# State-space part: order of the next chunk's decay work and the current chunk's state update on the GpSimd and TensorE streams

A Trainium2 kernel in raw Bass, reviewed for correctness before it was run.

## The reference

~~~python
import numpy as np
import jax
import jax.numpy as jnp
def _softmax(x, axis=-1):
    return jax.nn.softmax(x, axis=axis)
def _gelu(x):
    return jax.nn.gelu(x, approximate=True)
def _silu(x):
    return jax.nn.silu(x)
def _sigmoid(x):
    return jax.nn.sigmoid(x)
def _layernorm(x, axis=-1, eps=1e-05):
    m = jnp.mean(x, axis=axis, keepdims=True)
    v = jnp.var(x, axis=axis, keepdims=True)
    return (x - m) / jnp.sqrt(v + eps)
def _scatter_add(tgt, idx, src, axis=0):
    return tgt.at[idx].add(src)
def _segment_sum(src, seg, n):
    return jax.ops.segment_sum(src, seg, n)
kernel_name = 'mk_macaron_d1_jaxref_r4_d84acc'
def setup_inputs(seed: int=0):
    np.random.seed(seed)
    _w = jnp.asarray
    def _L0_attn_setup():
        import jax, jax.numpy as jnp
        import numpy as np
        D_MODEL = 512
        D_STATE = 64
        D_CONV = 4
        HEADDIM = 64
        NHEADS = D_MODEL // HEADDIM
        D_IN_PROJ = 2 * D_MODEL + 2 * D_STATE + NHEADS
        CONV_DIM = D_MODEL + 2 * D_STATE
        B = 2
        L = 256
        def _mamba_fwd(u, W_in, conv_w, conv_b, W_out, A_log, D_param, dt_bias):
            Bb, Ll, _ = u.shape
            proj = u @ W_in.T
            z, x, B_toks, C_toks, dt_toks = jnp.split(proj, [D_MODEL, 2 * D_MODEL, 2 * D_MODEL + D_STATE, 2 * D_MODEL + 2 * D_STATE], axis=-1)
            xBC = jnp.concatenate([x, B_toks, C_toks], axis=-1).transpose(0, 2, 1)
            xBC = jax.lax.conv_general_dilated(xBC, conv_w, window_strides=(1,), padding=[(D_CONV - 1, 0)], feature_group_count=CONV_DIM) + conv_b[None, :, None]
            xBC = jax.nn.silu(xBC.transpose(0, 2, 1))
            x, B_toks, C_toks = jnp.split(xBC, [D_MODEL, D_MODEL + D_STATE], axis=-1)
            A = -jnp.exp(A_log)
            dt = jax.nn.softplus(dt_toks + dt_bias)
            dA = jnp.exp(dt * A)
            xh = x.reshape(Bb, Ll, NHEADS, HEADDIM)
            def step(S, inp):
                dA_t, dt_t, B_t, C_t, x_t = inp
                S = S * dA_t[:, :, None, None] + jnp.einsum('bh,bn,bhp->bhpn', dt_t, B_t, x_t)
                y_t = jnp.einsum('bhpn,bn->bhp', S, C_t)
                return (S, y_t)
            S0 = jnp.zeros((Bb, NHEADS, HEADDIM, D_STATE), u.dtype)
            xs = (dA.transpose(1, 0, 2), dt.transpose(1, 0, 2), B_toks.transpose(1, 0, 2), C_toks.transpose(1, 0, 2), xh.transpose(1, 0, 2, 3))
            _, ys = jax.lax.scan(step, S0, xs)
            y = ys.transpose(1, 0, 2, 3) + D_param[None, None, :, None] * xh
            y = y * jax.nn.silu(z.reshape(Bb, Ll, NHEADS, HEADDIM))
            return y.reshape(Bb, Ll, D_MODEL) @ W_out.T
        key = jax.random.key(seed)
        ks = jax.random.split(key, 8)
        u = jax.random.normal(ks[0], (B, L, D_MODEL), jnp.float32)
        W_in = jax.random.normal(ks[1], (D_IN_PROJ, D_MODEL), jnp.float32) * 0.02
        conv_w = jax.random.normal(ks[2], (CONV_DIM, 1, D_CONV), jnp.float32) * 0.2
        conv_b = jnp.zeros((CONV_DIM,), jnp.float32)
        W_out = jax.random.normal(ks[3], (D_MODEL, D_MODEL), jnp.float32) * 0.02
        A_log = jnp.log(jax.random.uniform(ks[4], (NHEADS,), jnp.float32, 1.0, 16.0))
        D_param = jnp.ones((NHEADS,), jnp.float32)
        dt = jnp.exp(jax.random.uniform(ks[5], (NHEADS,), jnp.float32) * (np.float32(np.log(0.1)) - np.float32(np.log(0.001))) + np.float32(np.log(0.001)))
        dt = jnp.clip(dt, 0.0001)
        dt_bias = dt + jnp.log(-jnp.expm1(-dt))
        return dict(u=u, W_in=W_in, conv_w=conv_w, conv_b=conv_b, W_out=W_out, A_log=A_log, D_param=D_param, dt_bias=dt_bias)
    _L0_attn_in = _L0_attn_setup()
    def _L0_ffn_setup():
        import jax, jax.numpy as jnp
        import numpy as np
        D_MODEL = 512
        D_EXPERT = 2048
        EPS = 1e-08
        def ternary_quant(w):
            scale = jnp.mean(jnp.abs(w)) + EPS
            q = jnp.clip(jnp.round(w / scale), -1.0, 1.0) * scale
            return w + jax.lax.stop_gradient(q - w)
        key = jax.random.key(seed)
        k_x, k_up, k_gate, k_down = jax.random.split(key, 4)
        std_in = 1.0 / np.sqrt(D_MODEL)
        std_exp = 1.0 / np.sqrt(D_EXPERT)
        return {'x': jax.random.normal(k_x, (4, 512, D_MODEL), dtype=jnp.float32), 'W_up': jax.random.normal(k_up, (D_EXPERT, D_MODEL), dtype=jnp.float32) * std_in, 'W_gate': jax.random.normal(k_gate, (D_EXPERT, D_MODEL), dtype=jnp.float32) * std_in, 'W_down': jax.random.normal(k_down, (D_MODEL, D_EXPERT), dtype=jnp.float32) * std_exp}
    _L0_ffn_in = _L0_ffn_setup()
    _d = {'L0_attn_u': _L0_attn_in['u'], 'L0_attn_W_in': _L0_attn_in['W_in'], 'L0_attn_conv_w': _L0_attn_in['conv_w'], 'L0_attn_conv_b': _L0_attn_in['conv_b'], 'L0_attn_W_out': _L0_attn_in['W_out'], 'L0_attn_A_log': _L0_attn_in['A_log'], 'L0_attn_D_param': _L0_attn_in['D_param'], 'L0_attn_dt_bias': _L0_attn_in['dt_bias'], 'L0_ffn_W_up': _L0_ffn_in['W_up'], 'L0_ffn_W_gate': _L0_ffn_in['W_gate'], 'L0_ffn_W_down': _L0_ffn_in['W_down']}
    _x0 = _d['L0_attn_u']
    _d['L0_attn_u'] = jax.random.normal(jax.random.fold_in(jax.random.key(seed), 1), (2, 2048, 512), dtype=_x0.dtype)
    del _x0
    return _d
def reference(L0_attn_u, L0_attn_W_in, L0_attn_conv_w, L0_attn_conv_b, L0_attn_W_out, L0_attn_A_log, L0_attn_D_param, L0_attn_dt_bias, L0_ffn_W_up, L0_ffn_W_gate, L0_ffn_W_down):
    def _L0_attn_ref(u, W_in, conv_w, conv_b, W_out, A_log, D_param, dt_bias):
        import jax, jax.numpy as jnp
        import numpy as np
        D_MODEL = 512
        D_STATE = 64
        D_CONV = 4
        HEADDIM = 64
        NHEADS = D_MODEL // HEADDIM
        D_IN_PROJ = 2 * D_MODEL + 2 * D_STATE + NHEADS
        CONV_DIM = D_MODEL + 2 * D_STATE
        B = 2
        L = 256
        def _mamba_fwd(u, W_in, conv_w, conv_b, W_out, A_log, D_param, dt_bias):
            Bb, Ll, _ = u.shape
            proj = u @ W_in.T
            z, x, B_toks, C_toks, dt_toks = jnp.split(proj, [D_MODEL, 2 * D_MODEL, 2 * D_MODEL + D_STATE, 2 * D_MODEL + 2 * D_STATE], axis=-1)
            xBC = jnp.concatenate([x, B_toks, C_toks], axis=-1).transpose(0, 2, 1)
            xBC = jax.lax.conv_general_dilated(xBC, conv_w, window_strides=(1,), padding=[(D_CONV - 1, 0)], feature_group_count=CONV_DIM) + conv_b[None, :, None]
            xBC = jax.nn.silu(xBC.transpose(0, 2, 1))
            x, B_toks, C_toks = jnp.split(xBC, [D_MODEL, D_MODEL + D_STATE], axis=-1)
            A = -jnp.exp(A_log)
            dt = jax.nn.softplus(dt_toks + dt_bias)
            dA = jnp.exp(dt * A)
            xh = x.reshape(Bb, Ll, NHEADS, HEADDIM)
            def step(S, inp):
                dA_t, dt_t, B_t, C_t, x_t = inp
                S = S * dA_t[:, :, None, None] + jnp.einsum('bh,bn,bhp->bhpn', dt_t, B_t, x_t)
                y_t = jnp.einsum('bhpn,bn->bhp', S, C_t)
                return (S, y_t)
            S0 = jnp.zeros((Bb, NHEADS, HEADDIM, D_STATE), u.dtype)
            xs = (dA.transpose(1, 0, 2), dt.transpose(1, 0, 2), B_toks.transpose(1, 0, 2), C_toks.transpose(1, 0, 2), xh.transpose(1, 0, 2, 3))
            _, ys = jax.lax.scan(step, S0, xs)
            y = ys.transpose(1, 0, 2, 3) + D_param[None, None, :, None] * xh
            y = y * jax.nn.silu(z.reshape(Bb, Ll, NHEADS, HEADDIM))
            return y.reshape(Bb, Ll, D_MODEL) @ W_out.T
        return _mamba_fwd(u, W_in, conv_w, conv_b, W_out, A_log, D_param, dt_bias)
    def _L0_ffn_ref(x, W_up, W_gate, W_down):
        import jax, jax.numpy as jnp
        import numpy as np
        D_MODEL = 512
        D_EXPERT = 2048
        EPS = 1e-08
        def ternary_quant(w):
            scale = jnp.mean(jnp.abs(w)) + EPS
            q = jnp.clip(jnp.round(w / scale), -1.0, 1.0) * scale
            return w + jax.lax.stop_gradient(q - w)
        wu = ternary_quant(W_up)
        wg = ternary_quant(W_gate)
        wd = ternary_quant(W_down)
        up = jnp.einsum('bsd,ed->bse', x, wu)
        gate = jnp.einsum('bsd,ed->bse', x, wg)
        hidden = jax.nn.silu(up) * gate
        return jnp.einsum('bse,de->bsd', hidden, wd)
    x = L0_attn_u
    x = x + 0.5 * _L0_ffn_ref(_layernorm(x, axis=-1), L0_ffn_W_up, L0_ffn_W_gate, L0_ffn_W_down)
    x = x + _L0_attn_ref(_layernorm(x, axis=-1), L0_attn_W_in, L0_attn_conv_w, L0_attn_conv_b, L0_attn_W_out, L0_attn_A_log, L0_attn_D_param, L0_attn_dt_bias)
    x = x + 0.5 * _L0_ffn_ref(_layernorm(x, axis=-1), L0_ffn_W_up, L0_ffn_W_gate, L0_ffn_W_down)
    return x
_drawn_inputs = setup_inputs
def setup_inputs(seed=0):
    import zlib
    import numpy as np
    out = dict(_drawn_inputs(seed))
    spreads = {'L0_attn_conv_b': (0.0, 0.8), 'L0_attn_D_param': (1.0, 0.6)}
    factors = {'L0_attn_W_in': 3.683,
     'L0_attn_conv_w': 3.815,
     'L0_attn_W_out': 3.333,
     'L0_attn_A_log': 8.0,
     'L0_attn_dt_bias': 8.0}
    for name, (base, spread) in spreads.items():
        noise = np.random.default_rng([zlib.crc32(name.encode()), seed]).standard_normal(out[name].shape)
        drawn = base * np.exp(spread * noise) if base else spread * noise
        out[name] = jnp.asarray(drawn.astype(out[name].dtype))
    for name, factor in factors.items():
        out[name] = (out[name] * factor).astype(out[name].dtype)
    return out
~~~

## The kernel before

This version passed the check below.

Parts that the change does not touch are left out, as marked.

~~~python
from contextlib import ExitStack
import concourse.bass as bass
from concourse import mybir
F32 = mybir.dt.float32
F16 = mybir.dt.float16
F8 = mybir.dt.float8e4
ALU = mybir.AluOpType
ACT = mybir.ActivationFunctionType
AX = mybir.AxisListType
P = 128
B, L, D, E = 2, 2048, 512, 2048
H, N, HD = 8, 64, 64
KD, KE = D // P, E // P
TG = 512
CH = TG // P
NG = B * L // TG
GB = NG // B
NCONV = (D + 2 * N) // P
TAPS = 4
DTW = 32
W_IN = 2 * D + 2 * N + H
LN_EPS, Q_EPS = 1e-5, 1e-8
XS = 2.0 ** 9
HS = 2.0 ** -5
HT, HE, HK = TG // 2, D // 2, KE // 2
AS = 2.0 ** 7
A_MIN = -200.0
def macaron_kernel(nc, u, w_up, w_gate, w_down, w_in, w_out, conv_w, conv_b, head_par, out):
    top = ExitStack()
    def sb(ctx, name, shape, dt=F32):
        return ctx.enter_context(nc.sbuf_tensor(name, shape, dt))
    def ps(ctx, name, shape, dt=F32):
        return ctx.enter_context(nc.psum_tensor(name, shape, dt))
    def sem(ctx, name):
        return ctx.enter_context(nc.semaphore(name))
    def sems(ctx, name, n):
        return [sem(ctx, f"{name}{i}") for i in range(n)]
    with top:
# ... lines 39 to 71 left out
        N_LATE = len(late_loads)
# ... lines 73 to 82 left out
        def ffn_part(tag, first):
            ctx = ExitStack()
            with ctx:
# ... lines 86 to 98 left out
                NC = 1
# ... lines 100 to 178 left out
                TERNARY = ([(0, 0, 0, P), (0, 2, 0, P), (0, 0, P, 256), (0, 2, P, 256), (0, 0, 256, 512)]
# ... lines 180 to 183 left out
                N_TERN, T_EARLY, T_AFTER = len(TERNARY), 9, (1, 1, 1, 1, 1, 1, 1, 2, 1, 1, 2, 2, 2, 2, 0, 0)
                OWN = range(5)
                PARTIAL = (8, 5, 4)
                SILU_AT, HALF_AT = 5, (2, 9, 12)
                AT_DOWN = [n for n, (w, *_) in enumerate(TERNARY) if w == 2]
                SIGNED = [n for n in range(N_TERN) if n not in OWN]
# ... lines 190 to 194 left out
                def piece(n):
                    w, q, e0, e1 = TERNARY[n]
                    src = raw_q(w, q).rearrange("p (k e) -> p k e", k=4)[:, :, e0:e1]
                    if w < 2:
                        dst = (wu, wg)[w][:, :, q * 512 + e0:q * 512 + e1]
                    elif (q // 2, e0) == (0, HE):
                        dst = b12[:, 4 * q:4 * q + 4, :]
                    else:
# ... lines 203 to 220 left out
                PRODUCT = dict(P1=(0, 1, ((0, 0), (0, 1), (1, 0), (1, 1))), P2=(1, 0, ((0, 0),)), P3=(2, 6, ((0, 1),)),
                               P4=(3, 2, ((1, 0),)), P5=(4, 3, ((0, 1), (1, 1))), P6=(5, 4, ((0, 1), (1, 0), (1, 1))),
                               P7=(6, 5, ((1, 0), (1, 1))))
                ORDER = ("P2", "P1", "P3", "P5", "P7", "P6", "P4")
                T_ORDER = ("P5", "P7", "P6", "P4")
                STEPS = [sum(len(PRODUCT[name][2]) for name in ORDER[:j + 1]) for j in range(7)]
# ... lines 227 to 232 left out
                BANK = (0, 1, 2, 0, 1, 0, 1)
# ... lines 234 to 240 left out
                def product_at(g, name, p):
                    if name in ("P1", "P5", "P2") and p:
                        name, p = name + "n", p - 1
                    if p == 0:
                        n = ("P1", "P1n", "P5", "P6", "P2", "P7", "P3", "P5n", "P4", "P2n").index(name)
                    elif p < HK - 1:
                        n = 3 + 7 * p + ("P6", "P1n", "P7", "P3", "P5n", "P4", "P2n").index(name)
                    else:
# ... lines 249 to 255 left out
                def pair_sums_start(eng, ops, g, p):
# ... lines 257 to 259 left out
                    if g >= NC:
                        eng.wait_ge(hlo_done[p % 2], after(HK // 2 * g + p // 2))
                        if p == 0:
                            eng.wait_ge(hlo_done[1], after(HK // 2 * g))
                    elif p:
                        eng.wait_ge(hlo_done[(p - 1) % 2], after(HK // 2 * g + (p - 1) // 2 + 1))
                    else:
# ... lines 267 to 279 left out
                with nc.Block() as block:
                    @block.sync
                    def _(sp):
# ... lines 283 to 297 left out
                        def store(g):
                            sp.wait_ge(res_done, res_at(g, STEPS[-1]))
                            if first or g:
                                sp.dma_start(out_p[g], of_group(g)).then_inc(x_out, 16)
                            else:
# ... lines 303 to 330 left out
                        for g in range(NG):
                            if NC <= g + 1 < NG:
                                turn_sums(g + 1)
                            if first and g + 1 == NG - 1:
                                sp.wait_ge(st_turned, 32 * (NG - NC))
                                sp.wait_ge(t_done, 16)
                                for dst, src in late_loads:
                                    sp.dma_start(dst, src[:, :]).then_inc(late_in, 16)
                            if first or g < NG - 1:
                                store(g)
                            else:
# ... lines 342 to 344 left out
                            if g + 3 < NG:
                                load(g + 3, u_p if first else out_p)
                            elif first and g + 3 == NG:
                                load_next(NG)
                        if not first:
# ... lines 350 to 447 left out
                    def _(act):
# ... lines 449 to 462 left out
                        def sign(n):
                            w, m, src, dst = piece(n)
                            j = sign_at(n)
                            if j == 0:
                                for i in range(2):
                                    act.wait_ge(xlo_done[i], after(1))
                            elif j == 1:
                                act.wait_ge(sil_done, after(4))
                            else:
# ... lines 472 to 618 left out
                    def _(dve):
# ... lines 620 to 641 left out
                        def rows_start(g, c):
                            n = 2 * (g - NC) + c
                            dve.wait_ge(rstd_done, after(g + 1))
                            if n:
                                dve.wait_ge(rh_done, after(3 * n))
                                dve.wait_ge(rl_done, after(n))
                            elif first:
                                dve.wait_ge(tern_done, N_TERN)
                            normal(g, c, tr_ps[0][:, :]).then_inc(ln_step, 1)
# ... lines 651 to 693 left out
                        STEPS_OF = dict(P2=((rows_start, 0),), P1=((rows_sums, 0),), P5=((rows_low, 0), (rows_start, 1)),
                                        P7=((rows_sums, 1),), P6=((rows_low, 1),))
                        def add_products(g, ln):
                            for name in ORDER:
                                add_product(g, name)
                                if ln == NG and name == "P2":
                                    normalize(NG, xn)
                                elif ln is not None and ln < NG:
                                    for do, c in STEPS_OF.get(name, ()):
                                        do(ln, c)
# ... lines 704 to 898 left out
                    def _(pe):
# ... lines 900 to 932 left out
                        def product(g, name, m, p0=0, p1=HK):
# ... lines 934 to 953 left out
                            for p in range(p0, p1):
                                for part in (hhi, hlo):
                                    last = nc.tensor.matmul(at, part[:, p, kind, m * P:(m + 1) * P], wd[:, weight, p, :],
                                                            start=(p == 0 and part is hhi and (m == 0 or name != "P3")),
                                                            stop=(p == HK - 1 and part is hlo), skip_group_check=(name == "P3"))
                            if m == 1 and p1 == HK:
# ... lines 960 to 1012 left out
                        SEVEN = dict(P1=(wu[:, 0:2, :], 0), P2=(wu[:, 2:4, :], 1), P3=(ws[:, 3, :, :], 4), P4=(wg[:, 2:4, :], 6),
# ... lines 1014 to 1052 left out
                        def seven(g):
                            FILL = 5
# ... lines 1055 to 1059 left out
                            for p in range(HK):
                                p6(g, p)
                                if p == 0:
                                    p2(g, 0)
                                elif p < HK - 1:
                                    p1(g, p + 1)
                                else:
# ... lines 1067 to 1122 left out
        def ssm_part():
            ctx = ExitStack()
            with ctx:
# ... lines 1126 to 1206 left out
                y1_done = sem(ctx, "s_y1_done")
                y4_done = sem(ctx, "s_y4_done")
                s1_done = sem(ctx, "s_s1_done")
                s2_done = sem(ctx, "s_s2_done")
                res_done = sem(ctx, "s_res_done")
                dx_done = sem(ctx, "s_dx_done")
                dtxe_done = sem(ctx, "s_dtxe_done")
                first_dta_done = sem(ctx, "s_first_dta_done")
                first_dt_done = sem(ctx, "s_first_dt_done")
                first_dec_done = sem(ctx, "s_first_dec_done")
                set_done = sem(ctx, "s_set_done")
                a_exp_done = sem(ctx, "s_a_exp_done")
                chan_done = sem(ctx, "s_chan_done")
                a_neg_done = sem(ctx, "s_a_neg_done")
                done_before = ((stat_done, CH), (mv_done, 1), (var_done, 1), (rstd_done, 1), (xn_done, 1), (tr_done, KD),
                               *zip(wide_free, (KD // 2 + 2, KD // 2 + 1)))
                N_SET = 9
                W_TR, W_BC, W_DTA, W_DT, W_ALL = (0, 1, 2, 3), 4, 5, 6, 16
                CONV = (4, 0, 1, 2, 3)
                FIRST, LAST, BEHIND = (0, 0), (GB - 1, 1), (GB, 0)
                def w_conv(f, i):
                    return ((W_BC, 7, 8, 9, 10) if f is LAST else (7, 9, 10, 12, 14) if f is FIRST else (W_BC, 7, 8, 10, 13))[i]
                def w_z(f, i):
                    return ((11, 13, 14, 15) if f is LAST else (8, 11, 13, 15) if f is FIRST else (9, 11, 14, 15))[i]
                def w_dec(f):
                    return 12
                SP_STEPS, SP_HALF = 17, 9
                def order(g):
                    return 2 * g[0] + g[1]
                def follower(g):
                    return (g[0], 1) if g[1] == 0 else (g[0] + 1, 0)
                def tile(g, c):
                    return c if g is BEHIND else GB * CH * g[1] + CH * g[0] + c
                def wide_use(g, k):
                    return k % 2, W_ALL // 2 * order(g) + k // 2
                def behind_bank(k):
                    return wide[wide_use(BEHIND, k)[0]][:, :] if k < 2 else seg[:, (k - 2) * 512:(k - 1) * 512]
                def taken(eng, g, k):
                    bank, before = wide_use(g, k)
                    eng.wait_ge(wide_free[bank], after(before + 1))
                def cols(c):
                    return slice(c * P, (c + 1) * P)
                def heads(ap):
                    return ap.rearrange("p (h n) -> p h n", n=HD)
                def over(ap, n):
                    return ap.unsqueeze(2).to_broadcast([ap.shape[0], ap.shape[1], n])
                def to_end(b, c):
                    return dec[:, b, c * H:(c + 1) * H]
                def whole(b, c):
                    return dec[:, b, CH * H + c * H // 2:CH * H + (c + 1) * H // 2]
                def half(r):
                    return slice(r * N, (r + 1) * N)
                EVE = (GB - 1, 0)
                def final(g, c):
                    return (g is EVE or g is LAST) and c == CH - 1
                def all_groups(eng, group):
                    with eng.Fori(0, GB - 1) as j:
                        for b in range(B):
                            group((j, b), follower((j, b)), (j + 1, b))
                    group(EVE, LAST, None)
                    group(LAST, None, BEHIND)
                with nc.Block() as block:
                    @block.sync
                    def _(sp):
                        def move_c(f):
                            n = order(f)
                            sp.wait_ge(xc_done, after(NCONV * n + 1))
                            for dst in (cz[half(0), f[1], :], cc[half(0), f[1], :], cc[half(1), f[1], :]):
                                sp.dma_start(dst, xc[N:2 * N, f[1], 4, :]).then_inc(cc_in, 16)
                        def load(f):
                            sp.wait_ge(xn_done, after(order(f)))
                            sp.dma_start(xa[:, 2, :, :], out_v[:, bass.ds(tile(f, 0), CH), :]).then_inc(x_in, 16)
                        def load_chunk(f, c):
                            sp.dma_start(xa[:, 0, c, :], out_v[:, bass.ds(tile(f, c), 1), :]).then_inc(r_in, 16)
                        def store_chunk(g, c):
                            q = CH * order(g) + c
                            sp.wait_ge(res_done, after(q + 1))
                            sp.dma_start(out_v[:, bass.ds(tile(g, c), 1), :], xa[:, 0, c, :]).then_inc(chunks_out, 16)
                        start_counts(sp, [], done_before)
                        load((0, 1))
                        for c in range(CH):
                            load_chunk(FIRST, c)
                        sp.wait_ge(rows_out, 16 * NG)
                        sp.wait_ge(set_done, N_SET)
                        move_c(FIRST)
                        def group(g, front, ahead):
                            if g is EVE:
                                load(BEHIND)
                            elif g is not LAST:
                                load(ahead)
                            if front is not None:
                                move_c(front)
                            for c in range(CH):
                                store_chunk(g, c)
                                if front is not None:
                                    sp.wait_ge(chunks_out, 16 * (CH * order(g) + c + 1))
                                    load_chunk(front, c)
                        all_groups(sp, group)
                        sp.wait_ge(cc_in, 48 * NG)
                    @block.gpsimd
                    def _(pool):
                        start_counts(pool, [rstd_done, am_done, dx_done, dtxe_done, cd_done], done_before)
                        def mask(out, src, base, step, mult):
                            return nc.gpsimd.affine_select(out=out, in_=src, compare_op=ALU.is_ge, fill=0.0, base=base,
                                                           pattern=[[step, P]], channel_multiplier=mult)
                        nc.gpsimd.memset(hist[:, :, :, :], 0.0).then_inc(set_done, 1)
                        nc.gpsimd.memset(ones16[:, :], 1.0).then_inc(set_done, 1)
                        nc.gpsimd.memset(state[0], 0.0).then_inc(set_done, 1)
                        nc.gpsimd.memset(state[1], 0.0).then_inc(set_done, 1)
                        nc.gpsimd.memset(tri[:, :], 1.0).then_inc(set_done, 1)
                        nc.gpsimd.memset(cz, 0.0).then_inc(set_done, 1)
                        pool.wait_ge(set_done, 6)
                        mask(tri[:, :], tri[:, :], 0, 1, -1).then_inc(set_done, 1)
                        mask(tri16[:, :], ones16[:, :], 0, 1, -1).then_inc(set_done, 1)
                        mask(after16[:, :], ones16[:, :], -1, -1, 1).then_inc(set_done, 1)
                        pool.wait_ge(set_done, N_SET)
                        def inv_std(f):
                            pool.wait_ge(var_done, after(order(f) + 1))
                            nc.gpsimd.tensor_tensor(rstd[:, :], var[:, :], neg_half[:, :], ALU.pow).then_inc(rstd_done, 1)
                        def masked(g, c):
                            q = CH * order(g) + c
                            if c == 0:
                                pool.wait_ge(a_done, after(order(g) + 1))
                            pool.wait_ge(seg_done, after(q))
                            pool.wait_ge(cb_done, after(q))
                            for part in range(2):
                                for r in range(2):
                                    last = nc.gpsimd.tensor_tensor(
                                        am[:, part, 4 * r:4 * r + 4, :],
                                        tri16[:, :].unsqueeze(1).to_broadcast([P, H // 2, P]),
                                        al[:, g[1], part, c, 4 * r:4 * r + 4].unsqueeze(2).to_broadcast([P, H // 2, P]),
                                        ALU.mult)
                            last.then_inc(am_done, 1)
                        def group(g, front, ahead):
                            b = g[1]
                            for c in range(CH):
                                q = CH * order(g) + c
                                if c == 0:
                                    pool.wait_ge(xc_done, after(NCONV * (order(g) + 1)))
                                    pool.wait_ge(cc_in, 48 * (order(g) + 1))
                                    pool.wait_ge(first_dec_done, 1)
                                    taken(pool, g, w_dec(g))
                                pool.wait_ge(y1_done, after(q))
                                nc.gpsimd.tensor_tensor(dx[:, :, :], xc[:, b, 0:KD, cols(c)], over(chan_d, P), ALU.mult)\
                                  .then_inc(dx_done, 1)
                                if g is LAST and c < CH - 1:
                                    masked(g, c + 1)
                                pool.wait_ge(ecb_done, after(q + 1))
                                pool.wait_ge(y_done, after(q))
                                nc.gpsimd.tensor_tensor(cd[:, :, :], ecb[:, :, :],
                                                        cc[:, b, cols(c)].unsqueeze(1).to_broadcast([P, H // 2, P]), ALU.mult)\
                                  .then_inc(cd_done, 1)
                                if final(g, c):
                                    pool.sem_inc(dtxe_done, 1)
                                else:
                                    pool.wait_ge(dtx_done, after(q + 1))
                                    pool.wait_ge(st_done, after(q))
                                    nc.gpsimd.tensor_tensor(heads(dtxe[:, :]), heads(dtx[:, :]), over(to_end(b, c), HD), ALU.mult)\
                                      .then_inc(dtxe_done, 1)
                                if g is not LAST and c < CH - 1:
                                    masked(g, c + 1)
                                elif front is not None:
                                    masked(front, 0)
                                if c == 1 and ahead is not None:
                                    inv_std(ahead)
                        inv_std((0, 1))
                        masked((0, 0), 0)
                        pool.wait_ge(chan_done, 2)
                        all_groups(pool, group)
                    @block.scalar
                    def _(act):
                        start_counts(act, [*wide_free, pad_done, xc_done, exp_done, lx_done, ecb_done], done_before)
                        def copy_transposed(f, k):
                            bank, _ = wide_use(f, W_TR[k])
                            act.wait_ge(tr_done, after(KD * order(f) + k + 1))
                            nc.scalar.activation(xnt[:, k, :], wide[bank][:, :], ACT.Copy).then_inc(wide_free[bank], 1)
                        def high_parts(k0, k1):
                            act.wait_ge(z_in, after(KD * order(LAST) + CH))
                            for k in range(k0, k1):
                                act.wait_ge(tr_done, after(KD * order(BEHIND) + k + 1))
                                nc.scalar.activation(xhi[:, k], by_tile(behind_bank(k)), ACT.Copy, scale=XS)\
                                  .then_inc(xhi_done, 1)
                        def conv_start(f, i):
                            b, blk, n = f[1], CONV[i], NCONV * order(f) + i
                            bank, _ = wide_use(f, w_conv(f, i))
                            act.wait_ge(conv_in, after(n + 1))
                            act.wait_ge(tap_done, after((TAPS - 1) * n))
                            nc.scalar.activation(xpad[:, 0:TAPS - 1], hist[:, b, blk, :], ACT.Copy)
                            nc.scalar.activation(xpad[:, TAPS - 1:], wide[bank][:, :], ACT.Copy).then_inc(pad_done, 1)
                            act.wait_ge(pad_done, after(n + 1))
                            nc.scalar.activation(hist[:, b, blk, :], wide[bank][:, TG - TAPS + 1:], ACT.Copy)
                            nc.scalar.activation(xc[:, b, blk, :], wide[bank][:, :], ACT.Identity,
                                                 bias=cvb[:, blk:blk + 1], scale=cvw[:, blk, TAPS - 1:TAPS])\
                              .then_inc(wide_free[bank], 1)
                        def conv_end(f, i):
                            b, blk, n = f[1], CONV[i], NCONV * order(f) + i
                            act.wait_ge(tap_done, after((TAPS - 1) * (n + 1)))
                            nc.scalar.activation(xc[:, b, blk, :], xc[:, b, blk, :], ACT.Silu).then_inc(xc_done, 1)
                        def gate(f, i):
                            bank, _ = wide_use(f, w_z(f, i))
                            act.wait_ge(z_in, after(KD * order(f) + i + 1))
                            if f is LAST:
                                nc.scalar.activation(zs[:, f[1], :, cols(i)], wide[bank][:, :].rearrange("p (k t) -> p k t", k=KD),
                                                     ACT.Silu).then_inc(wide_free[bank], 1)
                            else:
                                nc.scalar.activation(zs[:, f[1], i, :], wide[bank][:, :], ACT.Silu).then_inc(wide_free[bank], 1)
                        def copy_dta(f, g):
                            act.wait_ge(dta_in, after(order(f) + 1))
                            if f is FIRST:
                                nc.scalar.activation(zs[:, f[1], KD - 1, :], out_ps[:, :], ACT.Copy).then_inc(first_dta_done, 1)
                                return
                            bank, _ = wide_use(f, W_DTA)
                            act.wait_ge(y4_done, after(CH * order(g)))
                            nc.scalar.activation(zs[:, f[1], KD - 1, :], wide[bank][:, :], ACT.Copy).then_inc(wide_free[bank], 1)
                        def softplus_exp(f):
                            act.wait_ge(abs_done, after(order(f) + 1))
                            nc.scalar.activation(sp_t[:, 1, :], sp_t[:, 0, :], ACT.Exp).then_inc(exp_done, 1)
# ... lines 1424 to 1489 left out
                    def _(dve):
# ... lines 1491 to 1580 left out
                        def group(g, front, ahead):
                            b = g[1]
                            for c in range(CH):
# ... lines 1584 to 1603 left out
                                if c:
                                    residual(g, c - 1)
                                elif g is LAST:
                                    residual(EVE, CH - 1)
                                if c == 0 and front is not None:
                                    taps(front, 0)
# ... lines 1610 to 1635 left out
                                if g is LAST:
                                    taken(dve, g, w_z(g, c))
                                elif c == 0:
                                    taken(dve, g, w_z(g, KD - 2))
                                    taken(dve, g, w_z(g, KD - 1))
# ... lines 1641 to 1654 left out
                            if g is LAST:
                                low_parts(0, KD)
                            if g is not EVE:
                                residual(g, CH - 1)
                        f1 = (0, 1)
# ... lines 1660 to 1678 left out
                    def _(pe):
# ... lines 1680 to 1775 left out
                            pe.wait_ge(y1_done, after(q))
                            pe.sem_inc(pe_free, 1)
                            nc.tensor.matmul(bc[:, 0:P], xc[:, b, 4, cols(c)], cz[:, b, cols(c)], start=True, stop=True)
                            nc.tensor.transpose(bc[:, P:2 * P], xc[:, b, 4, cols(c)], ident[:, :]).then_inc(bc_done, 1)
                        def turn_x(g, c):
                            q, b = CH * order(g) + c, g[1]
                            pe.wait_ge(ecb_done, after(q + 1))
                            for k in range(KD):
                                last = nc.tensor.transpose(turn[:, cols(k)], xc[:, b, k, cols(c)], ident[:, :])
                            last.then_inc(xt_done, 1)
                        def chunk_y(g, c):
                            q, b = CH * order(g) + c, g[1]
                            pe.wait_ge(btok_done, after(q + 1))
                            pe.wait_ge(dtx_done, after(q + 1))
                            pe.wait_ge(m_done, after(q + 1))
                            pe.wait_ge(s2_done, after(q))
                            pe.sem_inc(pe_free, 1)
                            for h in range(H):
                                nc.tensor.matmul(y_ps[half(h % 2), h // 2, :], dtx[:, h * HD:(h + 1) * HD], lx[:, h, :],
                                                 start=(h // 2 % 2 == 0), stop=False, skip_group_check=True)
                            pe.wait_ge(cd_done, after(q + 1))
                            pe.sem_inc(pe_free, 1)
                            for i in range(H // 2):
                                for r in range(2):
                                    h = r * H // 2 + i
                                    last = nc.tensor.matmul(y_ps[half(h % 2), h // 2, :], state[b][half(r), i * HD:(i + 1) * HD],
                                                            cd[half(r), i, :], start=False, stop=True, skip_group_check=True)
                            last.then_inc(y_done, 1)
                        def chunk_state(g, c):
                            q = CH * order(g) + c
                            if final(g, c):
                                pe.sem_inc(st_done, 1)
                                return
                            pe.wait_ge(y1_done, after(q + 1))
                            pe.wait_ge(dtxe_done, after(q + 1))
                            pe.sem_inc(pe_free, 1)
                            for r in range(2):
                                last = nc.tensor.matmul(st_ps[half(r), :], btok[:, :], dtxe[:, r * D // 2:(r + 1) * D // 2],
                                                        start=True, stop=True)
                            last.then_inc(st_done, 1)
                        def project_out(g, c):
                            q = CH * order(g) + c
                            pe.wait_ge(y4_done, after(q + 1))
                            pe.wait_ge(res_done, after(q))
                            for k in range(KD):
                                last = nc.tensor.matmul(out_ps[:, :], yv[:, k, :], wout[:, k, :],
                                                        start=(k == 0), stop=(k == KD - 1))
                            last.then_inc(out_done, 1)
                        def group(g, front, ahead):
                            for c in range(CH):
                                if front is not None and c == 0:
                                    transposes(front, 0, 2)
                                    chunk_decays(g, c, front)
                                else:
                                    chunk_decays(g, c)
                                chunk_start(g, c)
                                if c:
                                    project_out(g, c - 1)
                                elif g is LAST:
                                    project_out(EVE, CH - 1)
                                if front is not None and c == 0:
                                    project_conv(front, 0)
                                turn_x(g, c)
                                if front is not None:
                                    if c == 0:
                                        project_dta(front)
                                    if c == 3 and front is not LAST:
                                        sum_decays(front)
                                    if c:
                                        project_conv(front, c + 1, 0, KD // 2 if front is LAST else KD)
                                if g is LAST:
                                    project_z(g, c, KD // 2, KD)
                                chunk_y(g, c)
                                if front is not None and c == 0:
                                    project_dt(front)
                                    project_conv(front, 1)
                                if front is LAST and c:
                                    project_conv(front, c + 1, KD // 2, KD)
                                    if c == CH - 1:
                                        project_z(front, 0, 0, KD // 2)
                                        sum_decays(front)
                                elif front is not None and c:
                                    project_z(front, c - 1)
                                if g is LAST and c < CH - 1:
                                    project_z(g, c + 1, 0, KD // 2)
                                elif g is LAST:
                                    transposes(BEHIND, 0, KD // 2)
                                chunk_state(g, c)
                            if g is LAST:
                                transposes(BEHIND, KD // 2, KD)
                            if front is not None and front is not LAST:
                                project_z(front, CH - 1)
                            if g is not EVE:
                                project_out(g, CH - 1)
                        pe.wait_ge(late_in, 16 * N_LATE)
                        project_conv(FIRST, 0)
                        start_counts(pe, [tr_done, conv_in, dta_in, dt_in, z_in, dec_in, seg_done, cb_done, bc_done, xt_done, y_done, st_done,
                                          out_done], done_before)
                        project_dta(FIRST)
                        project_z(FIRST, 0)
                        project_dt(FIRST)
                        project_conv(FIRST, 1)
                        project_conv(FIRST, 2)
                        project_z(FIRST, 1)
                        project_conv(FIRST, 3)
                        project_z(FIRST, 2)
                        pe.wait_ge(set_done, N_SET)
                        sum_decays(FIRST)
                        project_conv(FIRST, 4)
                        project_z(FIRST, 3)
                        all_groups(pe, group)
        ffn_part("f1_", True)
        ssm_part()
        ffn_part("f2_", False)
def kernel(L0_attn_u, L0_attn_W_in, L0_attn_conv_w, L0_attn_conv_b, L0_attn_W_out, L0_attn_A_log, L0_attn_D_param,
           L0_attn_dt_bias, L0_ffn_W_up, L0_ffn_W_gate, L0_ffn_W_down):
    import numpy as np
    import concourse.bacc as bacc
    from concourse.bass_utils import run_bass_kernel_spmd
    def rows(w_t, blocks):
        n = w_t.shape[1]
        return np.ascontiguousarray(w_t.reshape(blocks, P, n).transpose(1, 0, 2).reshape(P, blocks * n))
    def quarters(w):
        v = np.asarray(w).T.reshape(KD, P, 4, E // 4).transpose(1, 2, 0, 3)
        return np.ascontiguousarray(v.reshape(P, KD * E))
    arrays = dict(
        u=np.ascontiguousarray(np.asarray(L0_attn_u).reshape(B * L, D)),
        w_up=quarters(L0_ffn_W_up),
        w_gate=quarters(L0_ffn_W_gate),
        w_down=rows(np.asarray(L0_ffn_W_down).T, KE),
        w_in=rows(np.roll(np.asarray(L0_attn_W_in), H, axis=0).T, KD),
        w_out=rows(np.asarray(L0_attn_W_out).T, KD),
        conv_w=rows(np.asarray(L0_attn_conv_w).reshape(NCONV * P, TAPS), NCONV),
        conv_b=rows(np.asarray(L0_attn_conv_b).reshape(NCONV * P, 1), NCONV),
        head_par=np.ascontiguousarray(np.tile(np.concatenate(
            [np.asarray(L0_attn_A_log), np.asarray(L0_attn_D_param), np.asarray(L0_attn_dt_bias)])[None, :], (P, 1))),
    )
    nc = bacc.Bacc("TRN2", target_bir_lowering=False, num_devices=1)
    args = [nc.dram_tensor("in_" + n, a.shape, mybir.dt.from_np(a.dtype), kind="ExternalInput").ap()
            for n, a in arrays.items()]
    res = nc.dram_tensor("res", (B * L, D), F32, kind="ExternalOutput").ap()
    macaron_kernel(nc, *args, res)
    r = run_bass_kernel_spmd(nc, [{"in_" + n: a for n, a in arrays.items()}], core_ids=[0])
    return r.results[0]["res"].reshape(B, L, D)
~~~

## The change

For the first chunk of every group but the last, and for the first three chunks of the next-to-last group, the decay work of the next chunk goes ahead of the state product of the current one. GpSimd writes the masked decays `am` for chunk c+1 before it scales `dtx` into `dtxe`, and TensorE runs `chunk_decays(g, c + 1)` before `chunk_state(g, c)`. ScalarE can then begin the exponentials of the next chunk earlier, instead of sitting behind the state path. One predicate, `decays_first`, drives both engines so that their orders agree.

~~~diff
--- before.py
+++ after.py
@@ -1258,8 +1258,10 @@
                     return slice(r * N, (r + 1) * N)
                 EVE = (GB - 1, 0)
                 def final(g, c):
                     return (g is EVE or g is LAST) and c == CH - 1
+                def decays_first(g, c):
+                    return c == 0 and g is not LAST or g is EVE and c < CH - 1
                 def all_groups(eng, group):
                     with eng.Fori(0, GB - 1) as j:
                         for b in range(B):
                             group((j, b), follower((j, b)), (j + 1, b))
@@ -1355,18 +1357,20 @@
                                 pool.wait_ge(y_done, after(q))
                                 nc.gpsimd.tensor_tensor(cd[:, :, :], ecb[:, :, :],
                                                         cc[:, b, cols(c)].unsqueeze(1).to_broadcast([P, H // 2, P]), ALU.mult)\
                                   .then_inc(cd_done, 1)
+                                if decays_first(g, c):
+                                    masked(g, c + 1)
                                 if final(g, c):
                                     pool.sem_inc(dtxe_done, 1)
                                 else:
                                     pool.wait_ge(dtx_done, after(q + 1))
                                     pool.wait_ge(st_done, after(q))
                                     nc.gpsimd.tensor_tensor(heads(dtxe[:, :]), heads(dtx[:, :]), over(to_end(b, c), HD), ALU.mult)\
                                       .then_inc(dtxe_done, 1)
-                                if g is not LAST and c < CH - 1:
+                                if g is not LAST and c < CH - 1 and not decays_first(g, c):
                                     masked(g, c + 1)
-                                elif front is not None:
+                                elif c == CH - 1 and front is not None:
                                     masked(front, 0)
                                 if c == 1 and ahead is not None:
                                     inv_std(ahead)
                         inv_std((0, 1))
@@ -1827,8 +1831,10 @@
                                     transposes(front, 0, 2)
                                     chunk_decays(g, c, front)
                                 else:
                                     chunk_decays(g, c)
+                                if c and decays_first(g, c - 1):
+                                    chunk_state(g, c - 1)
                                 chunk_start(g, c)
                                 if c:
                                     project_out(g, c - 1)
                                 elif g is LAST:
@@ -1859,9 +1865,10 @@
                                 if g is LAST and c < CH - 1:
                                     project_z(g, c + 1, 0, KD // 2)
                                 elif g is LAST:
                                     transposes(BEHIND, 0, KD // 2)
-                                chunk_state(g, c)
+                                if not decays_first(g, c):
+                                    chunk_state(g, c)
                             if g is LAST:
                                 transposes(BEHIND, KD // 2, KD)
                             if front is not None and front is not LAST:
                                 project_z(front, CH - 1)
~~~

## The check

The check is the build for the chip, then a run in the instruction-level simulator with its race detector on. The run must end, and the outputs must be finite and agree with the reference within bounds. The ways it can end:

A. it passes
B. a data race: two accesses to the same memory (SBUF, PSUM or DRAM) that nothing orders, a PSUM bank conflict among them
C. a semaphore race: a wait that different increments can meet, or an increment or clear that is not ordered with a wait and can change what the wait sees
D. deadlock or hang: instructions wait on each other for ever, whether the build finds the cycle, the simulator stops, or the run times out
E. NaN or inf turns up in an output or on the way
F. wrong values: finite, but they differ from the reference by more than the check allows
G. a read of memory that was never written or still holds another tile's data, or an access out of bounds
H. the build refuses the kernel: no space, an operand or instruction that the hardware rules do not allow, or a check of the builder such as low-precision accumulation
I. the chip stops the program with an error

## The review, before the run

**Call counts.** With CH = 4, `decays_first` holds for c = 0 of every group except LAST, and for c = 0, 1, 2 of EVE. On TensorE a deferred `chunk_state(g, c)` is issued once, in trip c+1 behind `if c and decays_first(g, c - 1)`. c = 3 is never deferred, so nothing crosses a group or a `Fori` edge. On GpSimd `masked(g, c + 1)` runs once per c < 3. The `elif` now asks for `c == CH - 1`, so a chunk that already ran `masked` cannot fall into `masked(front, 0)`. LAST keeps its own branch. Totals of `am_done`, `dtxe_done`, `st_done` and `pe_free` are unchanged.

**Deadlock.** The new order makes `chunk_state(c)` wait behind `chunk_decays(c+1)`, which needs `masked(c+1)`. That waits on `seg_done` and `cb_done` at `after(q)` for its own q, which are chunk c's products and are issued before `chunk_y(c)`. GpSimd reaches it after `cd(c)`, which waits for `ecb_done(q+1)` and `y_done(q)`. `dtxe(c)` then needs `dtx_done(q+1)` and `st_done(q)`; the latter is chunk c-1, already issued. No cycle appears in the visible code. The body of `chunk_decays` is hidden; it would have to wait on chunk c's state update to close one, and that wait sits in `chunk_y` (`pe.wait_ge(s2_done, after(q))`).

**`am`.** The waits on `seg_done` and `cb_done` still guard reuse.

**`dtxe`, `dtx`, `btok`.** `st_done(q)` protects `dtxe`. The next `btok` and `dtx` depend on `chunk_start(c+1)` and `turn_x(c+1)`. Both still follow `chunk_state(c)`, which waits for `dtxe_done(q+1)`.

**`lx`, `ecb`.** ScalarE may rewrite them after `chunk_decays(c+1)`. That still follows `chunk_y(c)`, which waited on `m_done` and `cd_done`, so the earlier readers are finished.

**PSUM.** The start flags in `chunk_y` (`h // 2 % 2 == 0`) imply that `y_ps` spans two banks. The waits suggest `bc` and `st_ps` share them, one at each end. `chunk_state` and `chunk_start` both keep their `y1_done` waits and their relative order. `turn_x` waits on `ecb_done`, so `turn` and the decay broadcast seem to share a bank. `chunk_y(c)` has waited on `dtx_done(q+1)` before the next decay product overwrites it. `chunk_decays(c+1)` may now overlap the read of `y_ps`, which appears to be in other banks.

**`state`.** `chunk_y(c+1)` still waits for the update of chunk c.

**Least trust: `pool.sem_inc(dtxe_done, 1)` at EVE, c = 3.** It follows the engine increment of `dtxe(EVE, 2)` on the same semaphore. Before, `ecb_done(q+1)` for chunk 3 implied `chunk_decays(3)`, which came after `chunk_state(2)` and its `dtxe_done` wait. That placed the bare increment after the engine increment. Now `chunk_decays(3)` comes first and the path is gone. GpSimd's other waits there, `y1_done(q)` and `y_done(q)`, concern chunk 2's output and not its `dtxe`.

The Trainium skill's PSUM page says a sequencer-only increment can fire while earlier engine work is in flight. On that reading `chunk_state(EVE, 2)` could be released by the wrong increment. Only program order on one engine is left: `dtxe(2)`, `dx(3)`, `cd(3)`, then the increment. Increments from one engine are normally taken as ordered, and `dx` and `cd` lie between, so the run itself should see the right sequence. Whether the detector separates sequencer from engine increments decides this point. TensorE's counterpart, `pe.sem_inc(st_done, 1)`, is safe because `chunk_y(EVE, 3)` waits on `s2_done`.

**Numerics, shapes, build.** Operands, dtypes and products are identical; only order moves.

A 0.53, B 0.08, C 0.27, D 0.06, E 0.01, F 0.02, G 0.01, H 0.01, I 0.01

Forecast: A

## The result

The version failed with a semaphore race.

~~~text
SemaphoreRace: Pool (I-5852) increments semaphore 208:s_dtxe_done from 28 to 29 and is not ordered after PE (I-8565)'s wait for it >= 28, which can be met by Pool (I-5846) (incremented it to 28) and also by this update: on hardware the wait may pass after either.
~~~

## The repair

A later version passed the same check. Against the failing version:

~~~diff
--- before.py
+++ after.py
@@ -1355,18 +1355,19 @@
                                     masked(g, c + 1)
                                 pool.wait_ge(ecb_done, after(q + 1))
                                 pool.wait_ge(y_done, after(q))
                                 nc.gpsimd.tensor_tensor(cd[:, :, :], ecb[:, :, :],
                                                         cc[:, b, cols(c)].unsqueeze(1).to_broadcast([P, H // 2, P]), ALU.mult)\
                                   .then_inc(cd_done, 1)
                                 if decays_first(g, c):
                                     masked(g, c + 1)
                                 if final(g, c):
+                                    pool.wait_ge(st_done, after(q))
                                     pool.sem_inc(dtxe_done, 1)
                                 else:
                                     pool.wait_ge(dtx_done, after(q + 1))
                                     pool.wait_ge(st_done, after(q))
                                     nc.gpsimd.tensor_tensor(heads(dtxe[:, :]), heads(dtx[:, :]), over(to_end(b, c), HD), ALU.mult)\
                                       .then_inc(dtxe_done, 1)
                                 if g is not LAST and c < CH - 1 and not decays_first(g, c):
                                     masked(g, c + 1)
                                 elif c == CH - 1 and front is not None:
~~~

## Why

**Counts.** `NG` is 8 and `GB` is 4, so `EVE = (GB - 1, 0)` has order 6 and its chunks have q = 24 to 27. Each chunk raises `dtxe_done` once. Chunk 2 of `EVE` (q = 26) is the 27th raise, and `chunk_state(EVE, 2)` waits for `after(27)`. Chunk 3 is `final`, so its raise is the bare `pool.sem_inc(dtxe_done, 1)`.

The message fits if the counts start one higher, so that I-5846 is the `dtxe` product of chunk 2 (to 28) and I-5852 is the bare raise (28 to 29). The body of `start_counts` is not printed, so that offset is inferred.

Two things support it. A final chunk's `chunk_state` returns without waiting on `dtxe_done`, so without the offset the printed TensorE code has no wait for 28. The instruction numbers also agree. After the chunk 2 product come the `y1_done` wait, `dx`, the `ecb_done` wait, the `y_done` wait, `cd`, and then the bare raise, which is six later if each wait is an instruction of its own. The other pairing, bare raise then first product of `LAST`, would have to hold all of `masked(front, 0)` in between: three waits and four products.

**What used to order it.** Every ordinary raise sits behind `pool.wait_ge(st_done, after(q))`. That means the previous chunk's `chunk_state` has finished, and so has any wait on `dtxe_done` that it made. The final branch has no such line.

Before the change it relied on `pool.wait_ge(ecb_done, after(q + 1))`. The exponential of chunk 3 needs `chunk_decays(EVE, 3)`, which TensorE issued after `chunk_state(EVE, 2)`.

**What the change did.** `decays_first(EVE, 2)` is true, so `chunk_state(EVE, 2)` moves behind `chunk_decays(EVE, 3)`. Now `ecb_done` for chunk 3 can arrive while TensorE has not yet passed its wait. The other two waits, `y1_done` and `y_done` at `after(27)`, concern chunk 2's output. `chunk_y(EVE, 2)` precedes the deferred `chunk_state`, so they order nothing here. The raise to 29 is therefore unordered with the wait for 28, and the wait can be met by either update. No printed wait places the bare raise after the completion of the chunk 2 product either.

**Why only this place.** For c = 0 in the looped groups, and for chunks 0 and 1 of `EVE`, the next raise is an ordinary one behind `st_done`. `LAST` also ends in a bare raise, but `decays_first` is false there. `chunk_state(LAST, 2)` still precedes `chunk_decays(LAST, 3)`.

**The repair.** It adds one line, `pool.wait_ge(st_done, after(q))`, before the bare raise. At `EVE`, chunk 3, q = 27, and the 27th `st_done` is the last matmul of `chunk_state(EVE, 2)`. When the wait passes, TensorE has already left its `dtxe_done` wait, and only the chunk 2 product could have let it through. This restores the missing order, so it is a cure and not a silencing.

It adds no cycle, since `chunk_state(EVE, 2)` needs nothing from the bare raise. At `LAST` the line repeats an order that already held. The reordering on both engines stays as it was, and that version passed.

**Not settled.** The body of `chunk_decays` is not printed; that `ecb_done` follows from it is inferred from the earlier version passing and this one racing. The message does not say whether the detector treats a bare raise differently from one attached to an engine product. Code that passed suggests that it does: `move_c` waits for `xc_done` at `after(NCONV * n + 1)`, and no printed line holds ScalarE's next `xc_done` raise, which is attached to an activation, behind that wait.

## On a chip

It could do harm: the Trainium skill's PSUM page says semaphore operations run on the sequencer, which waits only for earlier instructions to be dispatched. The bare raise could then land before the chunk 2 product finishes, and `chunk_state(EVE, 2)` would multiply stale or half-written `dtxe` into the state that `chunk_y(EVE, 3)` reads. This rests on that page and the code; nothing was run on a chip, and how likely the timing is remains open.

## The review in hindsight

The review found the exact place and the lost path through `ecb_done`, gave C 0.27, and still forecast A. The step that went wrong is "Increments from one engine are normally taken as ordered, and `dx` and `cd` lie between, so the run itself should see the right sequence."

That sentence assumes an order which the page cited just above it denies for a bare increment. In the run the two raises did come in the right sequence, 28 and then 29, but what counts is what is ordered: no printed wait placed the second after TensorE's wait, or after the completion of the product that carries the first.

The code showed this: the `else` branch has `pool.wait_ge(st_done, after(q))` before every ordinary raise, while the `if final(g, c)` branch beside it has none. Once the `ecb_done` path was seen to be gone, nothing printed ordered the raise behind the wait. The review applied that test to `pe.sem_inc(st_done, 1)` and closed it with `s2_done`; the same test on `dtxe_done` fails.

## What to carry to other kernels

When work is moved across a wait, list for each semaphore the next increment after every wait and name the line that holds it back until that wait has passed, or that places it after the increment the wait is meant for. Two increments seen to arrive in the right sequence in one run are not enough: if nothing orders them, a `>=` wait can also be met by the wrong one. Look hardest at bare increments that only keep a count in step: they skip the waits of the ordinary branch and may owe their order to program order elsewhere. A bare increment does not by itself signal that earlier engine work is complete.
